# A change to a kernel

A Trainium2 kernel in raw Bass. Each change is traced through the code before it is run; then its result is given, and at the end why.

## The inputs

From the reference program:

~~~python
kernel_name = 'mk_gnn_resnorm_d1_gnn_r64_321fbf'
_drawn_inputs = setup_inputs
def setup_inputs(seed: int=0):
    np.random.seed(seed)
    _w = jnp.asarray
    def _rec_inputs():
        import jax
        import jax.numpy as jnp
        _gk = jax.random.key(seed)
        x = -0.000202 + 1 * jax.random.normal(jax.random.fold_in(_gk, 1), (100000, 256), jnp.float32)
        src = jax.random.randint(jax.random.fold_in(_gk, 2), (25000,), 0, 100000, jnp.int32)
        dst = jnp.minimum((100000 * jax.random.uniform(jax.random.fold_in(_gk, 3), (25000,)) ** 2.0).astype(jnp.int32), 99999)
        _o = jnp.argsort(dst, stable=True)
        src = src[_o]
        dst = dst[_o]
        return (x, src, dst)
    x, src, dst = _rec_inputs()
    def _L0_gnn_setup():
        import jax, jax.numpy as jnp
        import numpy as np
        N_NODES = 25000
        N_EDGES = 6250
        D = 256
        key = jax.random.key(seed)
        k1, k2, k3, k4, k5 = jax.random.split(key, 5)
        feat = jax.random.normal(k1, (N_NODES, D), dtype=jnp.float32)
        src = jax.random.randint(k2, (N_EDGES,), 0, N_NODES, dtype=jnp.int32)
        dst = jax.random.randint(k3, (N_EDGES,), 0, N_NODES, dtype=jnp.int32)
        a = float(np.sqrt(6.0 / (D + D)))
        W1 = jax.random.uniform(k4, (D, D), minval=-a, maxval=a, dtype=jnp.float32)
        W2 = jax.random.uniform(k5, (D, D), minval=-a, maxval=a, dtype=jnp.float32)
        b = jnp.zeros((D,), dtype=jnp.float32)
        return {'feat': feat, 'W1': W1, 'W2': W2, 'b': b, 'src': src, 'dst': dst}
    _L0_gnn_all = _L0_gnn_setup()
    _L0_gnn_in = {k: v for k, v in _L0_gnn_all.items() if k in ('W1', 'W2', 'b')}
    del _L0_gnn_all
    return {'x': x, 'src': src, 'dst': dst, 'L0_gnn_W1': _L0_gnn_in['W1'], 'L0_gnn_W2': _L0_gnn_in['W2'], 'L0_gnn_b': _L0_gnn_in['b']}
def setup_inputs(seed=0):
    import zlib
    import numpy as np
    out = dict(_drawn_inputs(seed))
    spreads = {'L0_gnn_b': (0.0, 0.1)}
    factors = {}
    for name, (base, spread) in spreads.items():
        noise = np.random.default_rng([zlib.crc32(name.encode()), seed]).standard_normal(out[name].shape)
        drawn = base * np.exp(spread * noise) if base else spread * noise
        out[name] = jnp.asarray(drawn.astype(out[name].dtype))
    for name, factor in factors.items():
        out[name] = (out[name] * factor).astype(out[name].dtype)
    return out
~~~

## The kernel

This version passes the check below. Parts that the changes do not touch are left out, as marked.

~~~python
def gnn_resnorm(nc, x, src, dst, w1, w2, b, out):
    from contextlib import ExitStack
    import concourse.bass as bass
    from concourse import mybir
    F32, F16, BF16, I32 = mybir.dt.float32, mybir.dt.float16, mybir.dt.bfloat16, mybir.dt.int32
    ALU = mybir.AluOpType
    ACT = mybir.ActivationFunctionType
    P = 128
    N, D = x.shape
    E = src.shape[0]
    KB = D // P
    TE = P - 1
    USED = -(-E // TE)
    PAIRS = -(-USED // 2)
    TILES = 2 * PAIRS
    TOP = P
    REST = TILES - TOP
    E_LAST = E - (USED - 1) * TE
    LO = 2 * P
    HI = -(-N // LO)
    TABLE = LO * HI
    PAD_SRC = TABLE - 1
    PAD_DST = N + N // 2
    SKIP = 1 << 18
    LN_EPS = 1e-5
    SLOPE = 0.01
    assert PAD_SRC >= N and USED == TILES - 1
    R = 8
    ROWS = P * R
    CHUNKS = N // ROWS
    LEFT = N - CHUNKS * ROWS
    RL = 7
    PL = LEFT // RL
    STEPS = CHUNKS + 1
    NX = 8
    AHEAD = 3
    assert PL * RL == LEFT and PL <= P
    HT = 5
    BATCHES = -(-USED // HT)
    HB = 3
    PER_STEP = 3
    LS = -(-BATCHES // PER_STEP)
    LT = 6
    LOOKS = TILES // LT
    NL = 11
    assert LOOKS * LT == TILES and LOOKS % NL == 0
    KP = 25
    K = 2 * KP
    LEAD = KP - 2
    NM, NA, NZ, NS, NK = 3, 2, 3, 4, 3
    LAST = 9
    def batch(k):
        return range(HT * k, min(HT * (k + 1), USED))
    FIRST_PAIR, EVERY, EARLY = STEPS - 18, 2, 10
    order = []
    for c in range(STEPS + 4):
        order.append(("dense", c))
        if c >= FIRST_PAIR and (c - FIRST_PAIR) % EVERY == 0 and (c - FIRST_PAIR) // EVERY < EARLY:
            order.append(("pair", (c - FIRST_PAIR) // EVERY))
    pairs_in = sum(1 for kind, _ in order if kind == "pair")
    order += [("pair", q) for q in range(pairs_in, PAIRS + LAST + 1)]
    x_chunks = x[0:CHUNKS * ROWS, :].rearrange("(c p r) d -> c p (r d)", p=P, r=R)
    o_chunks = out[0:CHUNKS * ROWS, :].rearrange("(c p r) d -> c p (r d)", p=P, r=R)
    x_left = x[CHUNKS * ROWS:N, :].rearrange("(p r) d -> p (r d)", r=RL)
    o_left = out[CHUNKS * ROWS:N, :].rearrange("(p r) d -> p (r d)", r=RL)
    table = nc.dram_tensor("degree_root_table", (TABLE, 1), F32).ap()
    keys = nc.dram_tensor("edge_keys", (TILES * P,), F32).ap()
    ctx = ExitStack()
    with ctx:
        def sb(name, shape, dt=F32, stack=ctx):
            return stack.enter_context(nc.sbuf_tensor(name, shape, dt))
        def pb(name, shape, dt=F32):
            return ctx.enter_context(nc.psum_tensor(name, shape, dt))
        def sem(name):
            return ctx.enter_context(nc.semaphore(name))
        def sems(name, n):
            return [sem(f"{name}{k}") for k in range(n)]
        ident = sb("ident", [P, P])
        w_sb = sb("w_sb", [P, 2, KB, D])
        ones3 = sb("ones3", [3, P], BF16)
        eps = sb("eps", [P, 1])
        cst = sb("cst", [P, 1, D])
        bias3 = sb("bias3", [3, D], BF16)
        cols = sb("cols", [P, 3, TILES])
        tix = sb("tix", [P, TILES, 2], I32)
        rix = sb("rix", [P, TILES, 2], I32)
# ... lines 87 to 89 left out
        xy = sb("xy", [P, NX, R, D])
        bst = sb("bst", [P, 3, R, 6])
        mv = sb("mv", [P, NX, R, 2])
        std = sb("std", [P, NX, R])
        rstd = sb("rstd", [P, NX, R])
        nmr = sb("nmr", [P, NX, R])
        xd = sb("xd", [P, K, D])
        ss = sb("ss", [P, NS, 2])
        nrm = sb("nrm", [P, NS, 2])
        nrc = sb("nrc", [P, NS, 2])
        unit = sb("unit", [P, NS, 2])
        est = sb("est", [P, NS, 2, 6])
# ... lines 102 to 105 left out
        with ExitStack() as shared:
            iota_i = sb("iota_i", [P, HI], I32, stack=shared)
            bb = sb("bb", [P, D], stack=shared)
            csq = sb("csq", [P, D], stack=shared)
            cn = sb("cn", [P, 4], stack=shared)
            split_f = sb("split_f", [1, 2, D], stack=shared)
            split_h = sb("split_h", [1, 3, D], BF16, stack=shared)
            rows_i = sb("rows_i", [P, 3, 2, P], I32, stack=shared)
            rows_f = sb("rows_f", [P, 3, 2, P], stack=shared)
            rows_k = sb("rows_k", [P, 2, P], stack=shared)
            cols_i = sb("cols_i", [P, 2, TILES], I32, stack=shared)
            hilo_i = sb("hilo_i", [P, 2, 2, TILES], I32, stack=shared)
            same = sb("same", [P, TILES], stack=shared)
        xs = sb("xs", [P, K, D])
        with ExitStack() as early:
            iota_h = sb("iota_h", [P, HI], F16, stack=early)
            hilo = sb("hilo", [P, 2, 2, TILES], stack=early)
# ... lines 123 to 128 left out
        match = sb("match", [P, NM, 2, P])
        ab = sb("ab", [P, NA, 2, 2, KB, P])
        xdt = sb("xdt", [P, 2, 2, KB, P])
        z = sb("z", [P, NZ, 2, D])
        ps = [pb(f"ps{k}", [P, 512]) for k in range(8)]
        hist = ps[6:8]
        ps_s, ps_x, ps_e, ps_c, sq = ps[0:2], ps[2:4], ps[4:6], ps[6], ps[7]
        s_zero = sem("s_zero")
        s_xd_zero = sem("s_xd_zero")
        s_look_one = sem("s_look_one")
# ... lines 139 to 148 left out
        s_csq = sem("s_csq")
# ... lines 150 to 153 left out
        s_hist = sem("s_hist")
# ... lines 155 to 158 left out
        s_store = sems("s_store", NX)
        s_added = sem("s_added")
# ... lines 161 to 165 left out
        s_normed = sem("s_normed")
        s_look = sems("s_look", NL)
        s_lkp = sem("s_lkp")
        s_weight = sem("s_weight")
        s_rowsin = sems("s_rowsin", 8)
        s_kr = sems("s_kr", NK)
        s_match = sem("s_match")
        s_csum = sem("s_csum")
        s_carry = sem("s_carry")
        s_turned = sem("s_turned")
        s_xdt = sem("s_xdt")
        s_sums = sem("s_sums")
        s_ab = sem("s_ab")
        s_emb = sem("s_emb")
        s_z = sem("s_z")
        s_leaky = sem("s_leaky")
# ... lines 182 to 185 left out
        s_y = sem("s_y")
# ... lines 187 to 192 left out
        s_scat = sems("s_scat", 4)
        block = ctx.enter_context(nc.Block())
        def parts(c):
            return (PL, RL) if c == CHUNKS else (P, R)
        def is_chunk(c):
            return 0 <= c < STEPS
        def is_pair(q):
            return 0 <= q < PAIRS
        def rows_in(t):
            return s_rowsin[t % 8], 32 * (t // 8 + 1)
        @block.sync
        def _(sp):
            def load(c):
                slot = c % NX
                pc, rc = parts(c)
                if c >= NX:
                    sp.wait_ge(s_store[slot], 16 * (c // NX))
                sp.dma_start(xy[0:pc, slot, 0:rc, :].rearrange("p r d -> p (r d)"),
                             x_left if pc == PL else x_chunks[c]).then_inc(s_load[slot], 16)
            def store(c):
                slot = c % NX
                pc, rc = parts(c)
                sp.wait_ge(s_normed, c + 1)
                sp.dma_start(o_left if pc == PL else o_chunks[c],
                             xy[0:pc, slot, 0:rc, :].rearrange("p r d -> p (r d)")).then_inc(s_store[slot], 16)
            def load_keys(q):
                if q >= NK:
                    sp.wait_ge(s_match, q - NK + 1)
                sp.dma_start(kr[:, q % NK, :, :].rearrange("p t e -> p (t e)"),
                             keys[bass.ds(q * 2 * P, 2 * P)].rearrange("(o e) -> o e", o=1).to_broadcast([P, 2 * P])
                             ).then_inc(s_kr[q % NK], 16)
# ... lines 224 to 226 left out
                def shifted_rows(first, tiles, width):
                    return bass.AP(tensor=vec.tensor, offset=first * TE - 1 + on, ap=[[TE, tiles], [1, width]])
# ... lines 229 to 242 left out
            def dense_step(c):
                if is_chunk(c + AHEAD):
                    load(c + AHEAD)
                if is_chunk(c - 4):
                    store(c - 4)
            def pair_step(q):
                if is_pair(q + NK):
                    load_keys(q + NK)
# ... lines 251 to 261 left out
                    dense_step(n)
                else:
                    pair_step(n)
            store(STEPS - 1) if ("dense", STEPS + 3) not in order else None
            for slot in range(NX):
                sp.wait_ge(s_store[slot], 16 * (-(-(STEPS - slot) // NX)))
        @block.gpsimd
        def _(pool):
# ... lines 270 to 279 left out
            nc.gpsimd.memset(xd[:, :, :], 0.0).then_inc(s_xd_zero, 1)
            last_entry = pool.to_reg(TABLE - 1)
            last_row = pool.to_reg(N - 1)
            def gather(p):
                for t in (2 * p, 2 * p + 1):
                    if t >= 8:
                        pool.wait_ge(s_rowsin[t % 8], 32 * (t // 8))
                    for k, buf in enumerate((xs, xd)):
                        nc.gpsimd.indirect_dma_start(
                            buf[:, t % K, :], None, x,
                            bass.IndirectOffsetOnAxis(ap=rix[:, t, k:k + 1], axis=0),
                            bounds_check=last_row, oob_is_err=False).then_inc(s_rowsin[t % 8], 16)
            def next_gather(p):
                pool.wait_ge(s_sums, p - KP + 1)
                pool.wait_ge(s_scat[p % 4], 32 * ((p - KP) // 4 + 1))
                gather(p)
            def look_up(g):
                if g >= NL:
                    pool.wait_ge(s_look[g % NL], 32 * LT * (g // NL))
                for t in range(LT * g, LT * (g + 1)):
                    for k in range(2):
                        nc.gpsimd.indirect_dma_start(
                            look[:, t, k:k + 1], None, table,
                            bass.IndirectOffsetOnAxis(ap=tix[:, t, k:k + 1], axis=0),
                            bounds_check=last_entry, oob_is_err=False).then_inc(s_look[g % NL], 16)
            def scatter(p):
                pool.wait_ge(s_done, p + 1)
                if p >= 4:
                    pool.wait_ge(s_scat[p % 4], 32 * (p // 4))
                for t in (2 * p, 2 * p + 1):
                    nc.gpsimd.indirect_dma_start(
                        out, bass.IndirectOffsetOnAxis(ap=rix[:, t, 1:2], axis=0), xd[:, t % K, :], None,
                        bounds_check=last_row, oob_is_err=False).then_inc(s_scat[p % 4], 16)
            pool.wait_ge(s_rix, 2)
            pool.wait_ge(s_keys, 32)
            pool.wait_ge(s_bias3, 48)
            nc.gpsimd.memset(xs[0:1, 0, :], 0.0).then_inc(s_xd_zero, 1)
            pool.wait_ge(s_xd_zero, 2)
            for p in range(KP):
                if BATCHES * p // KP >= 3:
                    pool.wait_ge(s_hist, BATCHES * p // KP - 2)
                gather(p)
            pool.wait_ge(s_table, 32)
            for g in range(LOOKS):
                look_up(g)
            for slot in range(NX):
                pool.wait_ge(s_store[slot], 16 * (-(-(STEPS - slot) // NX)))
            for p in range(PAIRS):
                scatter(p)
                if is_pair(p + LEAD) and p + LEAD >= KP:
                    next_gather(p + LEAD)
            for slot in range(4):
                pool.wait_ge(s_scat[slot], 32 * (-(-(PAIRS - slot) // 4)))
        @block.scalar
        def _(act):
            act.wait_ge(s_leakyb, 1)
            nc.scalar.activation(csq[:, :], cst[:, 0, :], ACT.Square, accum_out=cn[:, 0:1]).then_inc(s_csq, 1)
            act.wait_ge(s_csq, 1)
            nc.scalar.activation(cn[:, 1:2], cn[:, 0:1], ACT.Sqrt).then_inc(s_csq, 1)
            def dense_norm(c, first, last):
                slot = c % NX
                pc, rc = parts(c)
                if first == 0:
                    act.wait_ge(s_rstd, c + 1)
                for r in range(first, min(last, rc)):
                    ins = nc.scalar.activation(xy[0:pc, slot, r, :], xy[0:pc, slot, r, :], ACT.Identity,
                                               scale=rstd[0:pc, slot, r:r + 1], bias=nmr[0:pc, slot, r:r + 1])
                if last == R:
                    ins.then_inc(s_normed, 1)
            def dense_std(c):
                slot = c % NX
                pc, rc = parts(c)
                act.wait_ge(s_var, c + 1)
                nc.scalar.activation(std[0:pc, slot, 0:rc], mv[0:pc, slot, 0:rc, 1], ACT.Sqrt,
                                     bias=eps[0:pc, :]).then_inc(s_std, 1)
            def dense_step(c):
                if is_chunk(c - 3):
                    dense_norm(c - 3, 0, R // 2)
                if is_chunk(c - 2):
                    dense_std(c - 2)
                if is_chunk(c - 3):
                    dense_norm(c - 3, R // 2, R)
            def table_root():
                act.wait_ge(s_clip, 1)
                nc.scalar.activation(root[:, :, :], root[:, :, :], ACT.Sqrt).then_inc(s_root, 1)
                act.wait_ge(s_root, 1)
                for m in range(2):
                    act.dma_start(table[m * P * HI:(m + 1) * P * HI, :].rearrange("(l h) o -> l (h o)", h=HI),
                                  root[:, m, :]).then_inc(s_table, 16)
            def carry(t):
                act.wait_ge(s_csum, t + 1)
                act.wait_ge(*rows_in(t + 1))
                nc.scalar.activation(xs[0:1, (t + 1) % K, :], ps_c[0:1, (t % 2) * D:(t % 2 + 1) * D],
                                     ACT.Copy).then_inc(s_carry, 1)
            def copy_turned(q):
                act.wait_ge(s_turned, q + 1)
                if q >= 2:
                    act.wait_ge(s_ab, q - 1)
                nc.scalar.activation(xdt[:, q % 2, :, :, :].rearrange("p h k e -> p (h k e)"), ps_x[q % 2][:, :],
                                     ACT.Copy).then_inc(s_xdt, 1)
            def copy_emb(q):
                act.wait_ge(s_emb, q + 1)
                if q >= NZ:
                    act.wait_ge(s_y, q - NZ + 1)
                nc.scalar.activation(z[:, q % NZ, :, :].rearrange("p h d -> p (h d)"), ps_e[q % 2][:, :],
                                     ACT.Copy).then_inc(s_z, 1)
            def squares(q):
                act.wait_ge(s_leaky, q + 1)
                if q >= NS:
                    act.wait_ge(s_norm, q - NS + 1)
                for h in range(2):
                    if h or q:
                        act.wait_ge(s_sq, 2 * q + h)
                    nc.scalar.activation(sq[:, 0:D], z[:, q % NZ, h, :], ACT.Square,
                                         accum_out=ss[:, q % NS, h:h + 1]).then_inc(s_sq, 1)
            def norms(q):
                act.wait_ge(s_sq, 2 * q + 2)
                if q >= NS:
                    act.wait_ge(s_clamp, q - NS + 1)
                nc.scalar.activation(nrm[:, q % NS, :], ss[:, q % NS, :], ACT.Sqrt).then_inc(s_norm, 1)
            def edge_std(q):
                act.wait_ge(s_evar, q + 1)
                if q >= NS:
                    act.wait_ge(s_ers, q - NS + 1)
                nc.scalar.activation(esd[:, q % NS, :], emv[:, q % NS, :, 1], ACT.Sqrt, bias=eps[:, :]).then_inc(s_esd, 1)
            def edge_norm(q):
                act.wait_ge(s_enm, q + 1)
                for h in range(2):
                    t = (2 * q + h) % K
                    ins = nc.scalar.activation(xd[:, t, :], xd[:, t, :], ACT.Identity,
                                               scale=ers[:, q % NS, h:h + 1], bias=enm[:, q % NS, h:h + 1])
                ins.then_inc(s_done, 1)
            def pair_step(q):
                if is_pair(q - 4):
                    copy_emb(q - 4)
                if is_pair(q):
                    carry(2 * q)
                if is_pair(q - 1):
                    copy_turned(q - 1)
                if is_pair(q - 5):
                    squares(q - 5)
                if is_pair(q - 8):
                    edge_std(q - 8)
                if is_pair(q) and q < PAIRS - 1:
                    carry(2 * q + 1)
                if is_pair(q - 9):
                    edge_norm(q - 9)
                if is_pair(q - 5):
                    norms(q - 5)
# ... lines 429 to 436 left out
        def _(dve):
            done = [0]
            def setup(ins):
                done[0] += 1
                ins.then_inc(s_setup, 1)
                dve.wait_ge(s_setup, done[0])
            dve.wait_ge(s_bias, 16)
            setup(nc.vector.tensor_copy(split_h[:, 0, :], bb[0:1, :]))
            nc.vector.scalar_tensor_tensor(out=cst[:, 0, :], in0=bb[:, :], scalar=SLOPE, in1=bb[:, :],
                                           op0=ALU.mult, op1=ALU.max).then_inc(s_leakyb, 1)
            setup(nc.vector.tensor_tensor(split_f[:, 0, :], bb[0:1, :], split_h[:, 0, :], ALU.subtract))
            setup(nc.vector.tensor_copy(split_h[:, 1, :], split_f[:, 0, :]))
# ... lines 449 to 452 left out
            dve.wait_ge(s_csq, 2)
            setup(nc.vector.tensor_scalar(cn[:, 2:3], cn[:, 1:2], 1e-12, None, ALU.max))
            setup(nc.vector.reciprocal(cn[:, 3:4], cn[:, 2:3]))
            setup(nc.vector.tensor_scalar(cst[:, 0, :], cst[:, 0, :], cn[:, 3:4], None, ALU.mult))
            dve.wait_ge(s_rows, 12 * 16)
            nc.vector.tensor_copy(rows_f[:, :, :, :], rows_i[:, :, :, :]).then_inc(s_rows_f, 1)
            dve.wait_ge(s_rows_f, 1)
# ... lines 460 to 477 left out
            def table_indices():
                for k in range(2):
                    last = nc.vector.scalar_tensor_tensor(out=tix[:, :, k], in0=hilo[:, 0, k, :], scalar=float(HI),
                                                          in1=hilo[:, 1, k, :], op0=ALU.mult, op1=ALU.add)
                setup(last)
                setup(nc.vector.memset(tix[0:1, :, :], SKIP))
            def one_hots(k):
                if k >= HB:
                    dve.wait_ge(s_hist, k - HB + 1)
                for t in batch(k):
                    nc.vector.tensor_scalar(oh_lo[:, k % HB, t % HT, :], iota_h[:, 0:LO], hilo[:, 0, 0, t:t + 1], None,
                                            ALU.is_equal)
                    last = nc.vector.tensor_scalar(oh_hi[:, k % HB, t % HT, :], iota_h[:, :], hilo[:, 1, 0, t:t + 1], None,
                                                   ALU.is_equal)
                last.then_inc(s_onehot, 1)
            def clip():
                dve.wait_ge(s_hist, BATCHES)
                nc.vector.tensor_scalar(root[:, 0, :], hist[0][:, 0:HI], 1.0, None, ALU.max)
                nc.vector.tensor_scalar(root[:, 1, :], hist[1][:, 0:HI], 1.0, None, ALU.max).then_inc(s_clip, 1)
            def dense_step(c):
                counted = range(PER_STEP * c, min(PER_STEP * (c + 1), BATCHES)) if c >= 0 else range(0)
                if is_chunk(c):
                    slot = c % NX
                    pc, rc = parts(c)
                    dve.wait_ge(s_load[slot], 16 * (c // NX + 1))
                    rows = xy[0:pc, slot, 0:rc, :]
                    nc.vector.tensor_tensor(rows, rows, cst[0:pc, :, :].to_broadcast([pc, rc, D]),
                                            ALU.add).then_inc(s_added, 1)
                for k in counted[0:1]:
                    one_hots(k)
                if is_chunk(c - 3):
                    slot = (c - 3) % NX
                    pc, rc = parts(c - 3)
                    dve.wait_ge(s_recip, c - 2)
                    nc.vector.scalar_tensor_tensor(
                        out=nmr[0:pc, slot, 0:rc], in0=mv[0:pc, slot, 0:rc, 0], scalar=-1.0,
                        in1=rstd[0:pc, slot, 0:rc], op0=ALU.mult, op1=ALU.mult).then_inc(s_rstd, 1)
                if is_chunk(c - 2):
                    slot = (c - 2) % NX
                    pc, rc = parts(c - 2)
                    dve.wait_ge(s_bst, c - 1)
                    for r in range(rc):
                        last = nc.vector.bn_aggr(mv[0:pc, slot, r, :], bst[0:pc, (c - 2) % 3, r, :])
                    last.then_inc(s_var, 1)
                if is_chunk(c - 1):
                    slot = (c - 1) % NX
                    pc, rc = parts(c - 1)
                    dve.wait_ge(s_added, c)
                    for r in range(rc):
                        last = nc.vector.bn_stats(bst[0:pc, (c - 1) % 3, r, :], xy[0:pc, slot, r, :])
                    last.then_inc(s_bst, 1)
                for k in counted[1:]:
                    one_hots(k)
                if is_chunk(c - 2):
                    slot = (c - 2) % NX
                    pc, rc = parts(c - 2)
                    dve.wait_ge(s_std, c - 1)
                    nc.vector.reciprocal(rstd[0:pc, slot, 0:rc], std[0:pc, slot, 0:rc]).then_inc(s_recip, 1)
            def edge_weights(g):
                dve.wait_ge(s_look[g % NL], 32 * LT * (g // NL + 1))
                if g >= 2:
                    dve.wait_ge(s_weight, g - 1)
                nc.vector.tensor_tensor(lk_p[:, g % 2, :], look[:, LT * g:LT * (g + 1), 0], look[:, LT * g:LT * (g + 1), 1],
                                        ALU.mult).then_inc(s_lkp, 1)
            def edge_weights_end(g):
                dve.wait_ge(s_lkp, g + 1)
                nc.vector.reciprocal(weight[:, LT * g:LT * (g + 1)], lk_p[:, g % 2, :]).then_inc(s_weight, 1)
            def match_keys(q):
                dve.wait_ge(s_kr[q % NK], 16 * (q // NK + 1))
                dve.wait_ge(s_weight, (2 * q + 1) // LT + 1)
                if q >= NM:
                    dve.wait_ge(s_sums, q - NM + 1)
                for h in range(2):
                    t = 2 * q + h
                    last = nc.vector.tensor_scalar(match[:, q % NM, h, :], kr[:, q % NK, h, :], cols[:, 1, t:t + 1],
                                                   weight[:, t:t + 1], ALU.is_equal, ALU.mult)
                last.then_inc(s_match, 1)
            def combine(q):
                dve.wait_ge(s_sums, q + 1)
                dve.wait_ge(s_xdt, q + 1)
                if q >= NA:
                    dve.wait_ge(s_emb, q - NA + 1)
                flat = "p h k e -> p (h k e)"
                turned = xdt[:, q % 2, :, :, :].rearrange(flat)
                nc.vector.tensor_tensor(ab[:, q % NA, 0, :, :, :].rearrange(flat), ps_s[q % 2][:, :], turned, ALU.add)
                nc.vector.tensor_tensor(ab[:, q % NA, 1, :, :, :].rearrange(flat), ps_s[q % 2][:, :], turned,
                                        ALU.mult).then_inc(s_ab, 1)
            def pair_step(q):
# ... lines 566 to 599 left out
                if is_pair(q - 5):
                    m = q - 5
                    dve.wait_ge(s_z, m + 1)
                    zm = z[:, m % NZ, :, :].rearrange("p h d -> p (h d)")
                    nc.vector.scalar_tensor_tensor(out=zm, in0=zm, scalar=SLOPE, in1=zm, op0=ALU.mult,
                                                   op1=ALU.max).then_inc(s_leaky, 1)
                if is_pair(q - 2):
                    combine(q - 2)
# ... lines 608 to 616 left out
                if is_pair(q - 6):
                    m = q - 6
                    dve.wait_ge(s_unit, m + 1)
                    for h in range(2):
                        t = (2 * m + h) % K
                        last = nc.vector.scalar_tensor_tensor(out=xd[:, t, :], in0=z[:, m % NZ, h, :],
                                                              scalar=unit[:, m % NS, h:h + 1], in1=xd[:, t, :],
                                                              op0=ALU.mult, op1=ALU.add)
                    last.then_inc(s_y, 1)
                if is_pair(q - 7):
                    m = q - 7
                    dve.wait_ge(s_y, m + 1)
                    if m >= NS:
                        dve.wait_ge(s_evar, m - NS + 1)
                    for h in range(2):
                        last = nc.vector.bn_stats(est[:, m % NS, h, :], xd[:, (2 * m + h) % K, :])
                    last.then_inc(s_est, 1)
            weighed = set()
            for kind, n in order:
# ... lines 636 to 643 left out
        def _(pe):
# ... lines 645 to 656 left out
                                               oh_hi[:, k % HB, t % HT, :], start=t == 0, stop=t == USED - 1)
                ins.then_inc(s_hist, 1)
            def carried(t):
                pe.wait_ge(*rows_in(t))
                if t >= 1:
                    pe.wait_ge(s_carry, t)
                nc.tensor.matmul(ps_c[0:1, (t % 2) * D:(t % 2 + 1) * D], match[:, t // 2 % NM, t % 2, 0:1], xs[:, t % K, :],
                                 start=True, stop=True).then_inc(s_csum, 1)
            def sums(t):
                q, h = t // 2, t % 2
                if h == 0 and q >= 2:
                    pe.wait_ge(s_ab, q - 1)
                if t == TILES - 1:
                    pe.wait_ge(s_carry, t)
                for k in range(KB):
                    at = (h * KB + k) * P
                    last = nc.tensor.matmul(ps_s[q % 2][:, at:at + P], xs[:, t % K, k * P:(k + 1) * P],
                                            match[:, q % NM, h, :], start=True, stop=True)
                if h == 1:
                    last.then_inc(s_sums, 1)
            def turn(q):
                if q >= 2:
                    pe.wait_ge(s_xdt, q - 1)
                for h in range(2):
                    t = 2 * q + h
                    pe.wait_ge(*rows_in(t))
                    for k in range(KB):
                        at = (h * KB + k) * P
                        last = nc.tensor.transpose(ps_x[q % 2][:, at:at + P], xd[:, t % K, k * P:(k + 1) * P], ident[:, :])
                last.then_inc(s_turned, 1)
            def products(q):
                pe.wait_ge(s_ab, q + 1)
                if q >= 2:
                    pe.wait_ge(s_z, q - 1)
                for h in range(2):
                    acc = ps_e[q % 2][:, h * D:(h + 1) * D]
                    for m in range(2):
                        for k in range(KB):
                            nc.tensor.matmul(acc, ab[:, q % NA, m, h, k, :], w_sb[:, m, k, :],
                                             start=(m == 0 and k == 0), stop=False)
                    last = nc.tensor.matmul(acc, ones3[:, :], bias3[:, :], start=False, stop=True)
                last.then_inc(s_emb, 1)
            def pair_step(q):
                if is_pair(q):
                    pe.wait_ge(s_match, q + 1)
                    carried(2 * q)
                if is_pair(q - 1):
                    sums(2 * (q - 1))
                    sums(2 * (q - 1) + 1)
                if is_pair(q) and q < PAIRS - 1:
                    carried(2 * q + 1)
                if is_pair(q):
                    turn(q)
                if is_pair(q - 3):
                    products(q - 3)
            pe.wait_ge(s_w, 32)
# ... lines 713 to 718 left out
_INS = ['x', 'src', 'dst', 'L0_gnn_W1', 'L0_gnn_W2', 'L0_gnn_b']
_OUTS = [((100000, 256), 'float32')]
def kernel(**inputs):
# ... lines 722 to 727 left out
    for name in _INS:
        a = _np.ascontiguousarray(inputs[name])
        arrays[f"in_{name}_dram"] = a
        args.append(nc.dram_tensor(f"in_{name}_dram", a.shape, _mybir.dt.from_np(a.dtype), kind="ExternalInput").ap())
    for i, (shape, dtype) in enumerate(_OUTS):
        dt = _mybir.dt.from_np(_np.dtype(dtype))
        args.append(nc.dram_tensor(f"out_{i}_dram", shape, dt, kind="ExternalOutput").ap())
# ... lines 735 to 739 left out
~~~

## The check

Each version is built for the chip and then run in the instruction-level simulator with its race detector on. The run must end, and the outputs must be finite and agree with the reference within bounds. A version can fail by a data race, a semaphore race, a deadlock, NaN or inf, wrong values, a read of memory that it has not written, or a refusal by the build. The simulator fills memory that was never written with NaN and refuses most reads of bytes that still belong to an earlier tile.

## Change 1, to the kernel above

~~~diff
--- before.py
+++ after.py
@@ -44,14 +44,14 @@
     LOOKS = TILES // LT
     NL = 11
     assert LOOKS * LT == TILES and LOOKS % NL == 0
-    KP = 25
-    K = 2 * KP
-    LEAD = KP - 2
-    NM, NA, NZ, NS, NK = 3, 2, 3, 4, 3
+    XP, DP = 18, 32
+    KX, KD = 2 * XP, 2 * DP
+    EARLY = 10
+    NM, NA, NZ, NS, NK = 3, 2, 2, 4, 3
     LAST = 9
     def batch(k):
         return range(HT * k, min(HT * (k + 1), USED))
-    FIRST_PAIR, EVERY, EARLY = STEPS - 18, 2, 10
+    FIRST_PAIR, EVERY = STEPS - 18, 2
     order = []
     for c in range(STEPS + 4):
         order.append(("dense", c))
@@ -79,7 +79,6 @@
         w_sb = sb("w_sb", [P, 2, KB, D])
         ones3 = sb("ones3", [3, P], BF16)
         eps = sb("eps", [P, 1])
-        cst = sb("cst", [P, 1, D])
         bias3 = sb("bias3", [3, D], BF16)
         cols = sb("cols", [P, 3, TILES])
         tix = sb("tix", [P, TILES, 2], I32)
@@ -93,7 +92,7 @@
         std = sb("std", [P, NX, R])
         rstd = sb("rstd", [P, NX, R])
         nmr = sb("nmr", [P, NX, R])
-        xd = sb("xd", [P, K, D])
+        xd = sb("xd", [P, KD, D])
         ss = sb("ss", [P, NS, 2])
         nrm = sb("nrm", [P, NS, 2])
         nrc = sb("nrc", [P, NS, 2])
@@ -107,6 +106,7 @@
             iota_i = sb("iota_i", [P, HI], I32, stack=shared)
             bb = sb("bb", [P, D], stack=shared)
             csq = sb("csq", [P, D], stack=shared)
+            cst = sb("cst", [P, D], stack=shared)
             cn = sb("cn", [P, 4], stack=shared)
             split_f = sb("split_f", [1, 2, D], stack=shared)
             split_h = sb("split_h", [1, 3, D], BF16, stack=shared)
@@ -116,7 +116,7 @@
             cols_i = sb("cols_i", [P, 2, TILES], I32, stack=shared)
             hilo_i = sb("hilo_i", [P, 2, 2, TILES], I32, stack=shared)
             same = sb("same", [P, TILES], stack=shared)
-        xs = sb("xs", [P, K, D])
+        xs = sb("xs", [P, KX, D])
         with ExitStack() as early:
             iota_h = sb("iota_h", [P, HI], F16, stack=early)
             hilo = sb("hilo", [P, 2, 2, TILES], stack=early)
@@ -130,9 +130,17 @@
         ab = sb("ab", [P, NA, 2, 2, KB, P])
         xdt = sb("xdt", [P, 2, 2, KB, P])
         z = sb("z", [P, NZ, 2, D])
+        sq = sb("sq", [P, D])
         ps = [pb(f"ps{k}", [P, 512]) for k in range(8)]
-        hist = ps[6:8]
-        ps_s, ps_x, ps_e, ps_c, sq = ps[0:2], ps[2:4], ps[4:6], ps[6], ps[7]
+        hist = ps[4:6]
+        ps_s, ps_x, ps_c = ps[0:2], ps[2], ps[6][0:1, 0:D]
+        ps_cst = ps[7][:, 0:D].rearrange("p (o d) -> p o d", o=1)
+        ring = [k % 3 for k in range(pairs_in - 3)]
+        ring += [3] + ring[-2:] + ring[-3:-2]
+        while len(ring) < PAIRS:
+            ring.append(ring[-4])
+        ps_e = [(ps[3], ps[4], ps[5], ps[7])[k] for k in ring]
+        first_on_cst = ring.index(3)
         s_zero = sem("s_zero")
         s_xd_zero = sem("s_xd_zero")
         s_look_one = sem("s_look_one")
@@ -167,7 +175,8 @@
         s_look = sems("s_look", NL)
         s_lkp = sem("s_lkp")
         s_weight = sem("s_weight")
-        s_rowsin = sems("s_rowsin", 8)
+        s_xsin = sems("s_xsin", 8)
+        s_xdin = sems("s_xdin", 8)
         s_kr = sems("s_kr", NK)
         s_match = sem("s_match")
         s_csum = sem("s_csum")
@@ -198,8 +207,10 @@
             return 0 <= c < STEPS
         def is_pair(q):
             return 0 <= q < PAIRS
-        def rows_in(t):
-            return s_rowsin[t % 8], 32 * (t // 8 + 1)
+        def sources_in(t):
+            return s_xsin[t % 8], 16 * (t // 8 + 1)
+        def dests_in(t):
+            return s_xdin[t % 8], 16 * (t // 8 + 1)
         @block.sync
         def _(sp):
             def load(c):
@@ -209,12 +220,6 @@
                     sp.wait_ge(s_store[slot], 16 * (c // NX))
                 sp.dma_start(xy[0:pc, slot, 0:rc, :].rearrange("p r d -> p (r d)"),
                              x_left if pc == PL else x_chunks[c]).then_inc(s_load[slot], 16)
-            def store(c):
-                slot = c % NX
-                pc, rc = parts(c)
-                sp.wait_ge(s_normed, c + 1)
-                sp.dma_start(o_left if pc == PL else o_chunks[c],
-                             xy[0:pc, slot, 0:rc, :].rearrange("p r d -> p (r d)")).then_inc(s_store[slot], 16)
             def load_keys(q):
                 if q >= NK:
                     sp.wait_ge(s_match, q - NK + 1)
@@ -243,8 +248,6 @@
             def dense_step(c):
                 if is_chunk(c + AHEAD):
                     load(c + AHEAD)
-                if is_chunk(c - 4):
-                    store(c - 4)
             def pair_step(q):
                 if is_pair(q + NK):
                     load_keys(q + NK)
@@ -262,7 +265,6 @@
                     dense_step(n)
                 else:
                     pair_step(n)
-            store(STEPS - 1) if ("dense", STEPS + 3) not in order else None
             for slot in range(NX):
                 sp.wait_ge(s_store[slot], 16 * (-(-(STEPS - slot) // NX)))
         @block.gpsimd
@@ -280,19 +282,24 @@
             nc.gpsimd.memset(xd[:, :, :], 0.0).then_inc(s_xd_zero, 1)
             last_entry = pool.to_reg(TABLE - 1)
             last_row = pool.to_reg(N - 1)
-            def gather(p):
+            def gather_sources(p):
+                if p >= XP:
+                    pool.wait_ge(s_sums, p - XP + 1)
                 for t in (2 * p, 2 * p + 1):
                     if t >= 8:
-                        pool.wait_ge(s_rowsin[t % 8], 32 * (t // 8))
-                    for k, buf in enumerate((xs, xd)):
-                        nc.gpsimd.indirect_dma_start(
-                            buf[:, t % K, :], None, x,
-                            bass.IndirectOffsetOnAxis(ap=rix[:, t, k:k + 1], axis=0),
-                            bounds_check=last_row, oob_is_err=False).then_inc(s_rowsin[t % 8], 16)
-            def next_gather(p):
-                pool.wait_ge(s_sums, p - KP + 1)
-                pool.wait_ge(s_scat[p % 4], 32 * ((p - KP) // 4 + 1))
-                gather(p)
+                        pool.wait_ge(s_xsin[t % 8], 16 * (t // 8))
+                    nc.gpsimd.indirect_dma_start(
+                        xs[:, t % KX, :], None, x, bass.IndirectOffsetOnAxis(ap=rix[:, t, 0:1], axis=0),
+                        bounds_check=last_row, oob_is_err=False).then_inc(s_xsin[t % 8], 16)
+            def gather_dests(p):
+                if p >= DP:
+                    pool.wait_ge(s_scat[(p - DP) % 4], 32 * ((p - DP) // 4 + 1))
+                for t in (2 * p, 2 * p + 1):
+                    if t >= 8:
+                        pool.wait_ge(s_xdin[t % 8], 16 * (t // 8))
+                    nc.gpsimd.indirect_dma_start(
+                        xd[:, t % KD, :], None, x, bass.IndirectOffsetOnAxis(ap=rix[:, t, 1:2], axis=0),
+                        bounds_check=last_row, oob_is_err=False).then_inc(s_xdin[t % 8], 16)
             def look_up(g):
                 if g >= NL:
                     pool.wait_ge(s_look[g % NL], 32 * LT * (g // NL))
@@ -308,32 +315,37 @@
                     pool.wait_ge(s_scat[p % 4], 32 * (p // 4))
                 for t in (2 * p, 2 * p + 1):
                     nc.gpsimd.indirect_dma_start(
-                        out, bass.IndirectOffsetOnAxis(ap=rix[:, t, 1:2], axis=0), xd[:, t % K, :], None,
+                        out, bass.IndirectOffsetOnAxis(ap=rix[:, t, 1:2], axis=0), xd[:, t % KD, :], None,
                         bounds_check=last_row, oob_is_err=False).then_inc(s_scat[p % 4], 16)
             pool.wait_ge(s_rix, 2)
             pool.wait_ge(s_keys, 32)
             pool.wait_ge(s_bias3, 48)
             nc.gpsimd.memset(xs[0:1, 0, :], 0.0).then_inc(s_xd_zero, 1)
             pool.wait_ge(s_xd_zero, 2)
-            for p in range(KP):
-                if BATCHES * p // KP >= 3:
-                    pool.wait_ge(s_hist, BATCHES * p // KP - 2)
-                gather(p)
+            for p in range(XP):
+                gather_sources(p)
+                gather_dests(p)
+            for p in range(XP, DP):
+                gather_dests(p)
             pool.wait_ge(s_table, 32)
             for g in range(LOOKS):
                 look_up(g)
+            for p in range(XP, XP + EARLY):
+                gather_sources(p)
             for slot in range(NX):
                 pool.wait_ge(s_store[slot], 16 * (-(-(STEPS - slot) // NX)))
             for p in range(PAIRS):
                 scatter(p)
-                if is_pair(p + LEAD) and p + LEAD >= KP:
-                    next_gather(p + LEAD)
+                if p >= 2 and is_pair(p + XP + EARLY - 2):
+                    gather_sources(p + XP + EARLY - 2)
+                if p >= 2 and is_pair(p + DP - 2):
+                    gather_dests(p + DP - 2)
             for slot in range(4):
                 pool.wait_ge(s_scat[slot], 32 * (-(-(PAIRS - slot) // 4)))
         @block.scalar
         def _(act):
             act.wait_ge(s_leakyb, 1)
-            nc.scalar.activation(csq[:, :], cst[:, 0, :], ACT.Square, accum_out=cn[:, 0:1]).then_inc(s_csq, 1)
+            nc.scalar.activation(csq[:, :], cst[:, :], ACT.Square, accum_out=cn[:, 0:1]).then_inc(s_csq, 1)
             act.wait_ge(s_csq, 1)
             nc.scalar.activation(cn[:, 1:2], cn[:, 0:1], ACT.Sqrt).then_inc(s_csq, 1)
             def dense_norm(c, first, last):
@@ -352,9 +364,17 @@
                 act.wait_ge(s_var, c + 1)
                 nc.scalar.activation(std[0:pc, slot, 0:rc], mv[0:pc, slot, 0:rc, 1], ACT.Sqrt,
                                      bias=eps[0:pc, :]).then_inc(s_std, 1)
+            def store(c):
+                slot = c % NX
+                pc, rc = parts(c)
+                act.wait_ge(s_normed, c + 1)
+                act.dma_start(o_left if pc == PL else o_chunks[c],
+                              xy[0:pc, slot, 0:rc, :].rearrange("p r d -> p (r d)")).then_inc(s_store[slot], 16)
             def dense_step(c):
                 if is_chunk(c - 3):
                     dense_norm(c - 3, 0, R // 2)
+                if is_chunk(c - 4):
+                    store(c - 4)
                 if is_chunk(c - 2):
                     dense_std(c - 2)
                 if is_chunk(c - 3):
@@ -368,20 +388,19 @@
                                   root[:, m, :]).then_inc(s_table, 16)
             def carry(t):
                 act.wait_ge(s_csum, t + 1)
-                act.wait_ge(*rows_in(t + 1))
-                nc.scalar.activation(xs[0:1, (t + 1) % K, :], ps_c[0:1, (t % 2) * D:(t % 2 + 1) * D],
-                                     ACT.Copy).then_inc(s_carry, 1)
+                act.wait_ge(*sources_in(t + 1))
+                nc.scalar.activation(xs[0:1, (t + 1) % KX, :], ps_c, ACT.Copy).then_inc(s_carry, 1)
             def copy_turned(q):
                 act.wait_ge(s_turned, q + 1)
                 if q >= 2:
                     act.wait_ge(s_ab, q - 1)
-                nc.scalar.activation(xdt[:, q % 2, :, :, :].rearrange("p h k e -> p (h k e)"), ps_x[q % 2][:, :],
+                nc.scalar.activation(xdt[:, q % 2, :, :, :].rearrange("p h k e -> p (h k e)"), ps_x[:, :],
                                      ACT.Copy).then_inc(s_xdt, 1)
             def copy_emb(q):
                 act.wait_ge(s_emb, q + 1)
                 if q >= NZ:
-                    act.wait_ge(s_y, q - NZ + 1)
-                nc.scalar.activation(z[:, q % NZ, :, :].rearrange("p h d -> p (h d)"), ps_e[q % 2][:, :],
+                    act.wait_ge(s_leaky, q - NZ + 1)
+                nc.scalar.activation(z[:, q % NZ, :, :].rearrange("p h d -> p (h d)"), ps_e[q][:, :],
                                      ACT.Copy).then_inc(s_z, 1)
             def squares(q):
                 act.wait_ge(s_leaky, q + 1)
@@ -390,7 +409,7 @@
                 for h in range(2):
                     if h or q:
                         act.wait_ge(s_sq, 2 * q + h)
-                    nc.scalar.activation(sq[:, 0:D], z[:, q % NZ, h, :], ACT.Square,
+                    nc.scalar.activation(sq[:, :], ps_e[q][:, h * D:(h + 1) * D], ACT.Square,
                                          accum_out=ss[:, q % NS, h:h + 1]).then_inc(s_sq, 1)
             def norms(q):
                 act.wait_ge(s_sq, 2 * q + 2)
@@ -405,7 +424,7 @@
             def edge_norm(q):
                 act.wait_ge(s_enm, q + 1)
                 for h in range(2):
-                    t = (2 * q + h) % K
+                    t = (2 * q + h) % KD
                     ins = nc.scalar.activation(xd[:, t, :], xd[:, t, :], ACT.Identity,
                                                scale=ers[:, q % NS, h:h + 1], bias=enm[:, q % NS, h:h + 1])
                 ins.then_inc(s_done, 1)
@@ -414,14 +433,14 @@
                     copy_emb(q - 4)
                 if is_pair(q):
                     carry(2 * q)
-                if is_pair(q - 1):
-                    copy_turned(q - 1)
                 if is_pair(q - 5):
                     squares(q - 5)
                 if is_pair(q - 8):
                     edge_std(q - 8)
                 if is_pair(q) and q < PAIRS - 1:
                     carry(2 * q + 1)
+                if is_pair(q):
+                    copy_turned(q)
                 if is_pair(q - 9):
                     edge_norm(q - 9)
                 if is_pair(q - 5):
@@ -442,7 +461,7 @@
                 dve.wait_ge(s_setup, done[0])
             dve.wait_ge(s_bias, 16)
             setup(nc.vector.tensor_copy(split_h[:, 0, :], bb[0:1, :]))
-            nc.vector.scalar_tensor_tensor(out=cst[:, 0, :], in0=bb[:, :], scalar=SLOPE, in1=bb[:, :],
+            nc.vector.scalar_tensor_tensor(out=cst[:, :], in0=bb[:, :], scalar=SLOPE, in1=bb[:, :],
                                            op0=ALU.mult, op1=ALU.max).then_inc(s_leakyb, 1)
             setup(nc.vector.tensor_tensor(split_f[:, 0, :], bb[0:1, :], split_h[:, 0, :], ALU.subtract))
             setup(nc.vector.tensor_copy(split_h[:, 1, :], split_f[:, 0, :]))
@@ -453,7 +472,7 @@
             dve.wait_ge(s_csq, 2)
             setup(nc.vector.tensor_scalar(cn[:, 2:3], cn[:, 1:2], 1e-12, None, ALU.max))
             setup(nc.vector.reciprocal(cn[:, 3:4], cn[:, 2:3]))
-            setup(nc.vector.tensor_scalar(cst[:, 0, :], cst[:, 0, :], cn[:, 3:4], None, ALU.mult))
+            setup(nc.vector.tensor_scalar(ps_cst[:, 0, :], cst[:, :], cn[:, 3:4], None, ALU.mult))
             dve.wait_ge(s_rows, 12 * 16)
             nc.vector.tensor_copy(rows_f[:, :, :, :], rows_i[:, :, :, :]).then_inc(s_rows_f, 1)
             dve.wait_ge(s_rows_f, 1)
@@ -501,7 +520,7 @@
                     pc, rc = parts(c)
                     dve.wait_ge(s_load[slot], 16 * (c // NX + 1))
                     rows = xy[0:pc, slot, 0:rc, :]
-                    nc.vector.tensor_tensor(rows, rows, cst[0:pc, :, :].to_broadcast([pc, rc, D]),
+                    nc.vector.tensor_tensor(rows, rows, ps_cst[0:pc, :, :].to_broadcast([pc, rc, D]),
                                             ALU.add).then_inc(s_added, 1)
                 for k in counted[0:1]:
                     one_hots(k)
@@ -600,8 +619,8 @@
                 if is_pair(q - 5):
                     m = q - 5
                     dve.wait_ge(s_z, m + 1)
-                    zm = z[:, m % NZ, :, :].rearrange("p h d -> p (h d)")
-                    nc.vector.scalar_tensor_tensor(out=zm, in0=zm, scalar=SLOPE, in1=zm, op0=ALU.mult,
+                    nc.vector.scalar_tensor_tensor(out=ps_e[m][:, :], in0=ps_e[m][:, :], scalar=SLOPE,
+                                                   in1=z[:, m % NZ, :, :].rearrange("p h d -> p (h d)"), op0=ALU.mult,
                                                    op1=ALU.max).then_inc(s_leaky, 1)
                 if is_pair(q - 2):
                     combine(q - 2)
@@ -618,8 +637,8 @@
                     m = q - 6
                     dve.wait_ge(s_unit, m + 1)
                     for h in range(2):
-                        t = (2 * m + h) % K
-                        last = nc.vector.scalar_tensor_tensor(out=xd[:, t, :], in0=z[:, m % NZ, h, :],
+                        t = (2 * m + h) % KD
+                        last = nc.vector.scalar_tensor_tensor(out=xd[:, t, :], in0=ps_e[m][:, h * D:(h + 1) * D],
                                                               scalar=unit[:, m % NS, h:h + 1], in1=xd[:, t, :],
                                                               op0=ALU.mult, op1=ALU.add)
                     last.then_inc(s_y, 1)
@@ -629,7 +648,7 @@
                     if m >= NS:
                         dve.wait_ge(s_evar, m - NS + 1)
                     for h in range(2):
-                        last = nc.vector.bn_stats(est[:, m % NS, h, :], xd[:, (2 * m + h) % K, :])
+                        last = nc.vector.bn_stats(est[:, m % NS, h, :], xd[:, (2 * m + h) % KD, :])
                     last.then_inc(s_est, 1)
             weighed = set()
             for kind, n in order:
@@ -657,10 +676,10 @@
                                                oh_hi[:, k % HB, t % HT, :], start=t == 0, stop=t == USED - 1)
                 ins.then_inc(s_hist, 1)
             def carried(t):
-                pe.wait_ge(*rows_in(t))
+                pe.wait_ge(*sources_in(t))
                 if t >= 1:
                     pe.wait_ge(s_carry, t)
-                nc.tensor.matmul(ps_c[0:1, (t % 2) * D:(t % 2 + 1) * D], match[:, t // 2 % NM, t % 2, 0:1], xs[:, t % K, :],
+                nc.tensor.matmul(ps_c, match[:, t // 2 % NM, t % 2, 0:1], xs[:, t % KX, :],
                                  start=True, stop=True).then_inc(s_csum, 1)
             def sums(t):
                 q, h = t // 2, t % 2
@@ -670,26 +689,28 @@
                     pe.wait_ge(s_carry, t)
                 for k in range(KB):
                     at = (h * KB + k) * P
-                    last = nc.tensor.matmul(ps_s[q % 2][:, at:at + P], xs[:, t % K, k * P:(k + 1) * P],
+                    last = nc.tensor.matmul(ps_s[q % 2][:, at:at + P], xs[:, t % KX, k * P:(k + 1) * P],
                                             match[:, q % NM, h, :], start=True, stop=True)
                 if h == 1:
                     last.then_inc(s_sums, 1)
             def turn(q):
-                if q >= 2:
-                    pe.wait_ge(s_xdt, q - 1)
+                if q >= 1:
+                    pe.wait_ge(s_xdt, q)
                 for h in range(2):
                     t = 2 * q + h
-                    pe.wait_ge(*rows_in(t))
+                    pe.wait_ge(*dests_in(t))
                     for k in range(KB):
                         at = (h * KB + k) * P
-                        last = nc.tensor.transpose(ps_x[q % 2][:, at:at + P], xd[:, t % K, k * P:(k + 1) * P], ident[:, :])
+                        last = nc.tensor.transpose(ps_x[:, at:at + P], xd[:, t % KD, k * P:(k + 1) * P], ident[:, :])
                 last.then_inc(s_turned, 1)
             def products(q):
                 pe.wait_ge(s_ab, q + 1)
-                if q >= 2:
-                    pe.wait_ge(s_z, q - 1)
+                if ring[q] in ring[:q]:
+                    pe.wait_ge(s_y, max(k for k in range(q) if ring[k] == ring[q]) + 1)
+                if q == first_on_cst:
+                    pe.wait_ge(s_added, STEPS)
                 for h in range(2):
-                    acc = ps_e[q % 2][:, h * D:(h + 1) * D]
+                    acc = ps_e[q][:, h * D:(h + 1) * D]
                     for m in range(2):
                         for k in range(KB):
                             nc.tensor.matmul(acc, ab[:, q % NA, m, h, k, :], w_sb[:, m, k, :],
@@ -703,10 +724,10 @@
                 if is_pair(q - 1):
                     sums(2 * (q - 1))
                     sums(2 * (q - 1) + 1)
+                if is_pair(q):
+                    turn(q)
                 if is_pair(q) and q < PAIRS - 1:
                     carried(2 * q + 1)
-                if is_pair(q):
-                    turn(q)
                 if is_pair(q - 3):
                     products(q - 3)
             pe.wait_ge(s_w, 32)
~~~

### Trace

1. Hunks in order.
- Constants: K=50 and KP=25 become XP=18, DP=32, KX=36, KD=64. NZ goes 3→2 and EARLY moves.
- `cst` moves to `shared` as [P, D]. `xd` has 64 slots and `xs` 36. `sq` becomes SBUF.
- PSUM: hist in banks 4-5, ps_x in bank 2, ps_c in bank 6 (one half), ps_cst in bank 7, ps_e a ring over 3, 4, 5, 7.
- `s_rowsin` splits into `s_xsin` and `s_xdin`, at 16 per tile.
- Stores move from SP to the scalar queue.
- Pool: separate source and destination gathers; the `s_hist` waits go; EARLY source gathers go before the store waits.
- Scalar: carry, copy_turned, copy_emb and squares get new operands and order.
- Vector: cst goes to PSUM; leaky in PSUM; y reads PSUM.
- PE: ring waits, one ps_x, one ps_c, turn before carried(2q+1).

2. Numbers: USED=197, PAIRS=99, TILES=198, STEPS=98, BATCHES=40. `order` places pairs at c=80,82..98, so pairs_in=10. The ring starts 0,1,2,0,1,2,0, then `[3] + ring[-2:] + ring[-3:-2]` adds 3,2,0,1, and it continues 3,2,0,1 with period 4. first_on_cst=7.

3. Space. xd +14 KiB, xs -14 KiB, permanent cst -1 KiB, z -2 KiB, sq +1 KiB. The final layout shrinks by 2 KiB and the early-stage layout by 1 KiB. `shared` gains 1 KiB to roughly 21 KB, under the 36 KiB of xs that replaces it. No space fault.

4. Is bank 7 overwritten while cst is live? products(7) runs in PE pair step 10 and has `pe.wait_ge(s_added, STEPS)`, 98 increments, one per dense add on completion. The last reader is chunk 97, placed before pair 9 in `order`. Closed. The add takes one PSUM input and one SBUF input; leaky takes ps_e and z; y takes ps_e and xd. The Trainium skill's PSUM page allows one PSUM tensor input per vector instruction, so all are legal. They write fp32.

5. Ring reuse. products(3) waits s_y≥1 (pair 0), products(8) s_y≥6, products(9) s_y≥7, products(10) s_y≥5, products(11) s_y≥8. Within a pair the accesses to ps_e run emb → copy (s_z) → leaky (s_leaky) → squares (s_sq) → norm/unit → y (s_y), alternating engines under waits. No bank has two engines at once. hist in banks 4-5 is read by `clip`; products(1) follows s_match, which follows weights, lookups, table and s_clip. Closed.

6. Does the s_y wait deadlock? PE step s has products(s-3) needing y(s-6) at the latest, in vector step s. Before it vector needs leaky(s-5): copy_emb from scalar step s-1, fed by PE step s-2. combine(s-2) needs sums from PE step s-1, copy_turned(s-2), and products(s-4) from PE step s-1. unit(s-6) follows norms at scalar step s-1. None needs PE step s. Parts of the vector pair_step are left out; the printed waits form no cycle.

7. z with NZ=2: its printed reader is now leaky, and copy_emb(q) waits s_leaky≥q-1, which is leaky(q-2). Squares and y read ps_e. Closed. `sq` is rewritten only behind `s_sq`, on the same engine.

8. One ps_x: turn(q) waits s_xdt≥q, so copy_turned(q-1) has read it. xdt slot q%2 waits s_ab≥q-1, which is combine(q-2). copy_turned(q) in scalar step q waits combine(q-2) in vector step q; the printed needs of that combine are sums, copies and products from step q-1 or before. One ps_c: carried(t) waits s_carry≥t, so carry(t-1) has read it. PE step q gives turn(q) before carried(2q+1); scalar does carry(2q), carry(2q+1), copy_turned(q). turn(q) waits only on copy_turned(q-1) and its destination gathers, so no cycle.

9. Semaphores: s_xsin[t%8] reaches 16*(t//8+1) only from tiles up to t, since tile t+8 is issued after that value. s_xdin likewise. gather_dests(p+30) waits for scatter(p-2) while the next scatter on that slot, p+2, is unissued. No increment is ambiguous.

10. Pool order. Sources 0..17, dests 0..31, lookups, then sources 18..27 waiting s_sums 1..10. sums of pair 9 is in PE step 10, needing sources of pair 10 at most and no scatter. Loop p=2 takes source 28 (s_sums≥11) and dest 32 (scatter 0). Later scatter(p) needs edge_norm(p) in scalar step p+9, whose carry needs sources of pair p+10; p+25 is already issued. No deadlock. All pairs to 98 are covered once. Padding tile 197 uses xs slot 17, already finite; xd is zeroed whole.

11. Stores. Scalar step c issues store(c-4) after `act.wait_ge(s_normed, c - 3)`, produced in step c-1. load(c+3) waits store(c-5), issued at step c-1. store(97) needs step 101, which `order` includes; the scalar loop is left out, so it is assumed to run `order` whole. Pool still waits all s_store before the first scatter, so `out` rows stay ordered.

12. Shared memory under xs. cst is read by the instruction that also reads cn in the same region, so the old guard covers it. What of the removed `s_hist` waits? They applied from p=2 (40*2//25=3), and implied that all vector setup was over before xs slots 4 and up were written. Now slots up to 35 are guarded by s_rix≥2, s_keys≥32, s_bias3≥48 and s_xd_zero≥2. `hilo_i` and `same` lie near 16-21 KB, under slots about 16-20. Where s_rix is raised relative to the hilo_i reads is in the left-out lines 460-477, so this stays open. rix depends on `same`, and iota_i under slots 0-1 never had the hist wait, which suggests pacing.

13. match, ab, xdt, z and sq overlay `early`. Their first writes follow match_keys(0), hence s_table and all 40 batches, so the one-hots are dead. Closed.

14. Weighing: every printed new access closes. The riskiest is products(7) over ps_cst, closed by `pe.wait_ge(s_added, STEPS)`. The remaining doubt is step 12, a possible race on unseen lines. A pass is forecast.

Verdict before the run: it passes the check (chance of passing: 77 in 100).

### Result

The version passed the check.

## Why change 1 passed

A near version failed with a data race:

~~~text
PsumBankConflict: PSUM bank conflict (core 0): PE WRITE(ps6) and the earlier DVE READ(ps6) both use PSUM bank 6, partitions 0-31, and nothing orders them: the earlier instruction is DVE instruction #1943 and engine PE is only synchronized with DVE instructions through #1940.
Prior Instruction I-8589 : DVE TensorTensor wait:S[s_load1]>=176 out=[dt.float32@xy_set+2048:[[16384, 128], [1, 2048]]] in=[dt.float32@xy_set+2048:[[16384, 128], [1, 2048]], dt.float32@ps6_set+256:[[512, 128], [0, 8], [1, 256]]] op=AluOpType.add  update:S[s_added]++1
[cut]
~~~

From that version to this one (the hunks that bear on the fault; 5 others are left out):

~~~diff
--- before.py
+++ after.py
@@ -134,6 +134,12 @@
         ps = [pb(f"ps{k}", [P, 512]) for k in range(8)]
         hist = ps[4:6]
-        ps_s, ps_x, ps_e = ps[0:2], ps[2], (ps[3], ps[4], ps[5], ps[7])
-        ps_c, ps_cst = ps[6][0:1, 0:D], ps[6][:, D:2 * D].rearrange("p (o d) -> p o d", o=1)
+        ps_s, ps_x, ps_c = ps[0:2], ps[2], ps[6][0:1, 0:D]
+        ps_cst = ps[7][:, 0:D].rearrange("p (o d) -> p o d", o=1)
+        ring = [k % 3 for k in range(pairs_in - 3)]
+        ring += [3] + ring[-2:] + ring[-3:-2]
+        while len(ring) < PAIRS:
+            ring.append(ring[-4])
+        ps_e = [(ps[3], ps[4], ps[5], ps[7])[k] for k in ring]
+        first_on_cst = ring.index(3)
         s_zero = sem("s_zero")
         s_xd_zero = sem("s_xd_zero")
@@ -700,8 +706,10 @@
             def products(q):
                 pe.wait_ge(s_ab, q + 1)
-                if q >= NE:
-                    pe.wait_ge(s_y, q - NE + 1)
+                if ring[q] in ring[:q]:
+                    pe.wait_ge(s_y, max(k for k in range(q) if ring[k] == ring[q]) + 1)
+                if q == first_on_cst:
+                    pe.wait_ge(s_added, STEPS)
                 for h in range(2):
-                    acc = ps_e[q % NE][:, h * D:(h + 1) * D]
+                    acc = ps_e[q][:, h * D:(h + 1) * D]
                     for m in range(2):
                         for k in range(KB):
~~~

The easiest place to break is the constant row in PSUM. Every dense add reads it from the vector queue, and those of chunks 81 to 97 stand after pair 0 in `order`, so TensorE may already be running pairs.

In the near version `ps_c` and `ps_cst` were two halves of bank 6. Its message names DVE's dense add, waiting `S[s_load1]>=176`. That is 16·11, so chunk 81, which follows pair 0 in `order`. The other side is `PE WRITE(ps6)`, likely the matmul in `carried`. Disjoint columns did not help: the message counts the bank and partitions 0-31. The Trainium skill's PSUM page likewise asks for a guard by bank and quadrant, not by address.

Here `ps_cst` is in bank 7, and `ps_c` has bank 6 without it. The `ring` starts 0,1,2,0,1,2,0, so bank 7 is first used by pair 7. `if q == first_on_cst: pe.wait_ge(s_added, STEPS)` holds that matmul until all 98 adds have completed. In `order` chunk 97 stands before pair 9, and `products(7)` runs in PE step 10, so the wait can be met. Reuse of each ring bank waits on `s_y` of that bank's previous pair.

The trace in hindsight. The forecast was right. Step 4 decided it, with the ring of step 2 and the reuse waits of step 5. Recounted: 10 pairs in `order`, ring 3,2,0,1 from pair 7, `s_y` thresholds 1, 6, 7, 5, 8; all agree. The trace never set out why sharing bank 6 would fail, though its reason for bank 7 is the real one. Step 12 rested on left-out lines and ended in a guess ("which suggests pacing"), and its "old guard covers it" names no line. The pass settles that the checker found no race there; it does not print the guard. Steps 6 and 11 leaned on left-out parts of `pair_step` and the scalar loop; the run ended, so no deadlock arose. Behaviour on a chip is not run.

To carry over. When a long-lived constant moves into PSUM, list every engine that touches its whole bank while it is read, disjoint columns included, and find the wait that holds the first later writer until the last read has completed.
